# A change to a kernel

A Trainium2 kernel in raw Bass for eight cores. Each change is traced through the code before it is run; then its result is given, and at the end why.

## The inputs

From the reference program:

~~~python
kernel_name = 'mk_decoder_postln_d1_seqx_r4_13d3c4'
~~~

The reference program's inputs, by name, type and shape, before any split over the cores:

~~~text
x: float32 [4, 1024, 256]
ctx_1024: float32 [4, 154, 256]
L0_attn_A_log: float32 [64]
L0_attn_B: float32 [64, 256]
L0_attn_C: float32 [256, 64]
L0_attn_D: float32 [256]
L0_attn_delta: float32 [256]
L0_attn_gamma: float32 [256]
L0_attn_beta: float32 [256]
L0_attn_freq_align: float32 [256]
L0_attn_reward: float32 [256]
L0_xattn_Wq: float32 [256, 256]
L0_xattn_Wkv: float32 [256, 512]
L0_xattn_Wout: float32 [256, 256]
L0_xattn_bout: float32 [256]
L0_ffn_w1_w: float32 [1024, 256]
L0_ffn_w1_s: float32 [1024]
L0_ffn_w2_w: float32 [1024, 256]
L0_ffn_w2_s: float32 [1024]
L0_ffn_h1_w: float32 [1024, 1024]
L0_ffn_h1_s: float32 [1024]
L0_ffn_h2_w: float32 [1024, 1024]
L0_ffn_h2_s: float32 [1024]
L0_ffn_w3_w: float32 [256, 1024]
L0_ffn_w3_s: float32 [256]
~~~

## The kernel

This version passes the check below. Parts that the changes do not touch are left out, as marked.

~~~python
import numpy as np
from collections import namedtuple
from contextlib import ExitStack
import concourse.bass as bass
from concourse import mybir
ALU = mybir.AluOpType
ACT = mybir.ActivationFunctionType
AX_X = mybir.AxisListType.X
F32 = mybir.dt.float32
F32R = mybir.dt.float32r
BF16 = mybir.dt.bfloat16
I32 = mybir.dt.int32
# ... lines 13 to 15 left out
B, L, D = 4, 1024, 256
# ... lines 17 to 20 left out
NS = 64
HD = D // 2
M = 154
H, DH = 16, 16
# ... lines 25 to 27 left out
KP = 1184
KT = 10
CK = KP - L
KE = CK + L // 2
TAIL_PAD = CK - P
TAIL = KEYS - P * (KT - 1)
# ... lines 34 to 58 left out
TR = 16 * len(TERMS)
# ... lines 60 to 67 left out
class Area:
# ... lines 69 to 77 left out
    def split(self, name, shape):
        high = self.take(name + "_high", [P] + shape, F32R)
        first = self.next
        low = self.take(name + "_low", [P] + shape, F32R)
        return high, low, Area(self.nc, first).take(name + "_raw", [P] + shape)
def dtype_size(dtype):
    return 2 if dtype == BF16 else 4
def split_low(eng, high, low, raw):
    return eng.tensor_tensor(low, raw, high.bitcast(F32), ALU.subtract)
def convolution(nc, m, a, sem):
    C, QT = 32, 4
    CD = D // QT
    BANKS = 4
# ... lines 91 to 192 left out
    def times_c(v, r):
        bank = P_BANK[r]
        sums = m.ps[:, bank:bank + 2, :].rearrange("p b (t s d) -> p s d (b t)", t=NT // 2, s=2)
        for s in range(2):
            c = cta[:, CD * s:CD * s + CD].unsqueeze(2).to_broadcast([P, CD, NT])
            last = v.tensor_tensor(CP[:, r, s], sums[:, s], c, ALU.mult)
# ... lines 199 to 204 left out
    def sync(sp):
# ... lines 206 to 221 left out
        for rows, first in zip(m.K, (0, CK)):
            for o in range(MASKED, MR):
                sp.dma_start(rows[o:o + 1, :, :], m.one_rows[:, first:first + rows.shape[2]]).then_inc(m.one_ld, 16)
    def gpsimd(gp):
# ... lines 226 to 241 left out
        gp.memset(m.c[2][:, :, M:CK], 0.0).then_inc(pool, 1)
# ... lines 243 to 259 left out
        gp.memset(m.one_rows[:, M:CK], 0.0).then_inc(m.ones, 1)
# ... lines 261 to 268 left out
            to = m.select[:, 0, part, :, DH * t:DH * (t + run)].rearrange("p h (r d) -> p h r d", r=run)
            gp.tensor_copy(to, heads.unsqueeze(2).to_broadcast([P, HG, run, DH])).then_inc(m.sel_rd, 1)
        for t, run in TERM_RUNS:
            for part in range(run):
                gp.tensor_copy(m.select[:, 1, part, :, DH * (t + part):DH * (t + part + 1)], heads).then_inc(m.sel_rd, 1)
        gp.wait_ge(w_ld, 64)
        raw = m.c[2]
        gp.tensor_copy(raw[:, :, CK:].rearrange("p k (r n) -> p k r n", r=HG - 1),
                       raw[:, :, P:CK].unsqueeze(2).to_broadcast([P, 2, HG - 1, TAIL_PAD])).then_inc(pool, 1)
        for n, (high, low, raw) in enumerate((m.w, m.c)):
            gp.wait_ge(w_hi, n + 1)
            split_low(gp, high[:, :, :], low[:, :, :], raw[:, :, :]).then_inc(m.wsp, 2)
        gp.wait_ge(m.y_ad, 4)
        for rows, name, cols, first, to, n in ((m.K[0], "key_mask_rows", KP, L, 0, CK), (m.K[0], "key_mask_rows", KP, 0, CK, KE - CK),
                                               (m.K[1], "key_mask_rows", KP, KE - CK, 0, KP - KE), (m.Q, "tile_rows", OWN, 0, 0, OWN)):
            src = bass.AP(a[name].tensor, first, [[cols, NO], [0, H], [1, n]])
            gp.dma_start(rows[TR:MASKED, :, to:to + n], src).then_inc(m.fixed_ld, 16)
    def scalar(act):
        for g in range(QT):
            act.dma_start(dg[C * g:C * g + C, :, :],
                          a["conv_rows"][:, CD * g:CD * g + CD].partition_broadcast(C)).then_inc(dg_ld, 16)
        act.wait_ge(par, 16)
        act.activation(e_col[:, :], column(A_COL), ACT.Exp).then_inc(a_dn, 1)
        act.activation(e_row[:, :], column(A_ROW, NS), ACT.Exp).then_inc(a_dn, 1)
        act.wait_ge(io, 4)
        act.wait_ge(v_dn, 2)
        act.activation(window[:, 0:C], down_row[:, :], ACT.Exp, scale=z_col[:, 0:1]).then_inc(a_dn, 1)
        for r in range(QT):
            rows = slice(C * r, C * r + C)
            act.activation(prev[rows, :], z_row[rows, :], ACT.Exp, scale=to_end[rows, r:r + 1]).then_inc(a_dn, 1)
        act.activation(whole[:, :], up_row[:, C - 1:P - 1:C], ACT.Exp, scale=z_col[:, 0:1]).then_inc(a_dn, 1)
        act.activation(decay[:, :], column(OWN_LAG, 3), ACT.Exp, scale=z_col[:, 0:1]).then_inc(a_dn, 1)
        act.activation(carried[:, :], up_row[:, 0:C], ACT.Exp, scale=z_col[:, 0:1]).then_inc(a_dn, 1)
        for r in range(QT):
            act.wait_ge(xc_mm, r + 1)
            act.activation(XC[:, :, NT * r:NT * r + NT], m.ps[:, XC_BANK + r, :].rearrange("p (t d) -> p d t", t=NT),
                           ACT.Copy).then_inc(xc_cp, 1)
        act.wait_ge(sp_dn, 3)
        tile_sums, states = CP[:, QT - 1], SR[:, 0]
        for o, col in ((0, SECOND), (1, FIRST)):
            act.activation(states[:, :, :, o::2], tile_sums[:, :, :, 1 - o::2], ACT.Copy,
                           scale=column(col)).then_inc(sx, 1)
        act.wait_ge(s1_mm, 1)
        to, of = by_chunk(slice(0, 2))
        act.activation(to, of, ACT.Copy).then_inc(s1_cp, 1)
        act.wait_ge(w_ld, 64)
        for n, (high, low, raw) in enumerate((m.w, m.c)):
            if n:
                act.wait_ge(pool, 18)
            act.activation(high[:, :, :], raw[:, :, :], ACT.Copy).then_inc(w_hi, 1)
        for b in (1, 3):
            to, of = conv_out(b)
            act.wait_ge(y_mm, b + 1)
            act.activation(to, of, ACT.Copy).then_inc(y_ac, 1)
        act.wait_ge(pool, 3)
        act.activation(table[:, :], m.eps[:, 0:1], ACT.Sqrt)
        act.wait_ge(m.wo_ld, 32)
        act.activation(m.wo[0][:, :, :], m.wo[2][:, :, :], ACT.Copy).then_inc(w_hi, 1)
        def deviation(r, g):
            sl = slice(GT * g, GT * g + GT)
            act.wait_ge(ln_v[r], GT * g + GT)
            act.activation(sd[:, r, sl], mv[:, r, sl, 1], ACT.Sqrt, bias=m.eps[:, 0:1]).then_inc(ln_s[r], 1)
        def normalise(g):
            act.wait_ge(sh_rd, g + 1)
            for t in range(GT * g, GT * g + GT):
                act.activation(m.x1[:, t, :], Y[:, t, :], ACT.Identity,
                               scale=rs[:, 1, t:t + 1], bias=shift[:, t:t + 1]).then_inc(x1_rd, 1)
        def high(i):
            kt, tg = i % 2, i // 2
            act.wait_ge(tr, i + 1)
            act.activation(m.x1h[:, kt, 512 * tg:512 * tg + 512], m.ps[:, i, :], ACT.Copy).then_inc(tr_h, 1)
# ... lines 340 to 352 stand in the diff
        v.wait_ge(a_dn, 2)
        v.tensor_scalar(z_col[:, :], e_col[:, :], column(DELTA), -1.0, ALU.mult, ALU.mult).then_inc(v_dn, 1)
        v.tensor_scalar(z_row[:, :], e_row[:, :], column(DELTA), -1.0, ALU.mult, ALU.mult).then_inc(v_dn, 1)
        v.tensor_tensor(cta[:, :], column(C_COLS, HD), column(FA_COLS, HD), ALU.mult).then_inc(v_dn, 1)
        v.wait_ge(pool, 4)
        v.tensor_reduce(same[:, :], m.ident[:, :].rearrange("p (g l) -> p l g", g=QT), AX_X, ALU.add).then_inc(v_dn, 1)
        v.wait_ge(dg_ld, 16 * QT)
        v.tensor_tensor(dfa[:, :], dg[:, D_ROW, :], dg[:, FA_ROW, :], ALU.mult).then_inc(v_dn, 1)
        for o, col in ((0, FIRST), (1, SECOND)):
            v.tensor_scalar(reward2[:, :, o], dg[:, REWARD, :], column(col), None, ALU.mult).then_inc(rw, 1)
        v.wait_ge(v_dn, 5)
        v.tensor_tensor(DD[:, :, :], same[:, :].unsqueeze(1).to_broadcast([P, CD, C]),
                        dfa[:, :].unsqueeze(2).to_broadcast([P, CD, C]), ALU.mult).then_inc(v_dn, 1)
        v.wait_ge(v_dn, 6)
        per = C // BANKS
        for n, bank in enumerate(TZ_BANKS):
            v.wait_ge(tz_mm, min(n, 2) + 1)
            ls = slice(per * bank, per * bank + per)
            v.tensor_tensor(TZ[:, :, ls], m.ps[:, bank, :].rearrange("p (l d) -> p d l", l=per), DD[:, :, ls],
                            ALU.add).then_inc(tz_cp, 1)
        own, other, pair = (decay[:, i:i + 1] for i in range(3))
        def step(out, state, by, add):
            return v.scalar_tensor_tensor(out.rearrange("p s d t -> p (s d t)"), state.rearrange("p s d t -> p (s d t)"),
                                          by, add.rearrange("p s d t -> p (s d t)"), ALU.mult, ALU.add)
        for r in range(2):
            v.wait_ge(part_mm, r + 1)
            times_c(v, r).then_inc(part_rd, 1)
        v.wait_ge(a_dn, 10)
        v.wait_ge(part_rd, 2)
        step(CP[:, 1], CP[:, 0], whole[:, 0:1], CP[:, 1]).then_inc(sp_dn, 1)
        for r in range(2, QT):
            v.wait_ge(part_mm, r + 1)
            times_c(v, r).then_inc(part_rd, 1)
            v.wait_ge(part_rd, r + 1)
            v.wait_ge(sp_dn, r - 1)
            step(CP[:, r], CP[:, r - 1], whole[:, 0:1], CP[:, r]).then_inc(sp_dn, 1)
        v.wait_ge(sp_dn, 3)
        pairs = "p s d j -> p (s d) j"
        ce, r0, rj, cs = (x.rearrange(pairs) for x in (CP[:, QT - 1], R0[:, :, :, :], R[:, :, :, :], SR[:, 0]))
        v.tensor_scalar(r0, ce[:, :, 0::2], other, None, ALU.mult).then_inc(sv, 1)
        v.wait_ge(sv, 1)
        v.scalar_tensor_tensor(rj, ce[:, :, 1::2], own, r0, ALU.mult, ALU.add).then_inc(sv, 1)
        for j in range(1, 3):
            v.wait_ge(sv, 1 + j)
            v.scalar_tensor_tensor(rj[:, :, j], rj[:, :, j - 1], pair, rj[:, :, j], ALU.mult, ALU.add).then_inc(sv, 1)
        v.wait_ge(sv, 4)
        v.wait_ge(sx, 2)
        for o, by in ((0, own), (1, other)):
            v.scalar_tensor_tensor(cs[:, :, 2 + o::2], rj[:, :, 0:3], by, cs[:, :, 2 + o::2], ALU.mult,
                                   ALU.add).then_inc(cs_rd, 1)
        v.wait_ge(cs_rd, 2)
        for r in range(1, QT):
            step(SR[:, r], SR[:, 0], whole[:, r - 1:r], CP[:, r - 1]).then_inc(cs_rd, 1)
        v.wait_ge(s1_mm, 1)
        to, of = by_chunk(slice(2, BANKS))
        v.tensor_copy(to, of).then_inc(s1_cp, 1)
        v.wait_ge(ln_ld, 16)
        v.wait_ge(x_ld, 16)
        v.tensor_tensor(XB[:, :, :], X[:, :, :], ln_rows[:, 1, :].unsqueeze(1).to_broadcast([P, NT, D]),
                        ALU.add).then_inc(xb_rd, 1)
        for b in (0, 2):
            to, of = conv_out(b)
            v.wait_ge(y_mm, b + 1)
            v.tensor_copy(to, of).then_inc(y_ad, 2)
        v.wait_ge(y_ad, BANKS)
        v.wait_ge(y_ac, 2)
        def statistics(r, g):
            for t in range(GT * g, GT * g + GT):
                v.bn_stats(stats[:, r, t, :], Y[:, t, :]).then_inc(st_rd[r], 1)
            for t in range(GT * g, GT * g + GT):
# ... lines 423 to 457 left out
    def tensor(pe):
# ... lines 459 to 466 left out
        for i in range(C):
            for g in range(QT):
                h = g // 2
                l = (i + C // BANKS * h) % C
                half, first = slice(NS * h, NS * h + NS), CD * (l % (C // BANKS))
                mm = nc.tensor.matmul(m.ps[C * g:C * g + C, l // (C // BANKS), first:first + CD],
                                      window[half, C - 1 - l:2 * C - 1 - l], cta[half, CD * (g % 2):CD * (g % 2) + CD],
# ... lines 474 to 481 left out
                                      X[rows, :, CD * g:CD * g + CD], start=True, stop=True, tile_position=(C * r, C * g))
            mm.then_inc(xc_mm, 1)
        def part_sums(first):
            for h, tg in ((0, 0), (1, 1), (0, 1), (1, 0)):
                for r in range(first, first + 2):
                    rows = slice(C * r, C * r + C)
                    mm = nc.tensor.matmul(m.ps[NS * h:NS * h + NS, P_BANK[r] + tg, :], prev[rows, :],
                                          X[rows, 4 * tg:4 * tg + 4, HD * h:HD * h + HD], start=True, stop=True,
                                          tile_position=(C * r, NS * h))
                    if (h, tg) == (1, 0):
                        mm.then_inc(part_mm, 1)
        pe.wait_ge(a_dn, 7)
        pe.wait_ge(tz_cp, BANKS)
        part_sums(0)
        pe.wait_ge(xc_cp, QT)
        part_sums(2)
        pe.wait_ge(part_rd, 2)
        for i in range(CD):
            for g in range(QT):
                d, rows = (i + DB * g) % CD, slice(C * g, C * g + C)
                mm = nc.tensor.matmul(m.ps[rows, d // DB, C * (d % DB):C * (d % DB) + C], TZ[rows, d, :], XC[rows, d, :],
                                      start=True, stop=True, tile_position=(C * g, C * g))
        mm.then_inc(s1_mm, 1)
        pe.wait_ge(cs_rd, 2)
        pe.wait_ge(part_rd, 4)
        pe.wait_ge(a_dn, 10)
        for r in range(QT):
            pe.wait_ge(cs_rd, 2 + r)
            for g in (0, 2, 1, 3):
                half = slice(NS * (g // 2), NS * (g // 2) + NS)
                mm = nc.tensor.matmul(m.ps[C * r:C * r + C, Y_BANK + g, :], carried[half, :],
                                      SR[half, r, g % 2].rearrange("p d t -> p (d t)"),
                                      start=True, stop=False, skip_group_check=True, tile_position=(NS * (g // 2), C * r))
        mm.then_inc(carry, 1)
        pe.wait_ge(carry, 1)
        pe.wait_ge(s1_cp, 2)
        pe.wait_ge(rw, 2)
        for g in range(QT):
            row = C * g
            nc.tensor.matmul(m.ps[0:C, Y_BANK + g, :].rearrange("p (d t) -> p d t", t=NT)[:, :, 0:2],
                             m.ident[row:row + 1, row:row + C], reward2[row:row + 1, :, :],
                             start=False, stop=False, skip_group_check=True, tile_position=(row, 0))
        for r in range(QT):
            for g in range(QT):
                rows = slice(C * g, C * g + C)
                mm = nc.tensor.matmul(m.ps[C * r:C * r + C, Y_BANK + g, :], m.ident[rows, rows],
                                      S1[rows, :, NT * r:NT * r + NT], start=False, stop=True,
                                      skip_group_check=True, tile_position=(C * g, C * r))
                if r == QT - 1:
                    mm.then_inc(y_mm, 1)
    def keep_busy(pe, count):
        for _ in range(count):
            nc.tensor.matmul(m.ps[:, 3, :], m.ident_bf[:, :], m.mask[:, 0:512], start=True, stop=True)
    def transposes(pe, tg):
        pe.wait_ge(pool, 9)
        pe.wait_ge(x1_rd, 4 * tg + 4)
        for i in range(2 * tg, 2 * tg + 2):
            kt = i % 2
            for j in range(4):
                mm = nc.tensor.transpose(m.ps[:, i, P * j:P * j + P],
                                         m.x1[:, 4 * tg + j, P * kt:P * kt + P], m.ident[:, :])
            mm.then_inc(tr, 1)
    m.pool, m.w_hi = pool, w_hi
    m.y_ac = y_ac
    return dict(sync=sync, gpsimd=gpsimd, scalar=scalar, vector=vector, tensor=tensor, transposes=transposes, keep_busy=keep_busy)
def projections(nc, m, a, sem):
    big = Area(nc, m.arena)
    parts = big.take("parts", [P, 8, 3, 512], BF16)
    Unit = namedtuple("Unit", "kind mt first cols slot bank")
    c0, k0, qa0 = Unit("c", 0, 0, CK, 0, 4), Unit("k", 0, 0, 512, 1, 4), Unit("q", 0, 0, 256, 2, 5)
    c1, k1, qa1 = Unit("c", 1, 0, CK, 3, 5), Unit("k", 1, 0, 512, 4, 0), Unit("q", 1, 0, 256, 5, 1)
# ... lines 553 to 560 stand in the diff
    s1 = sem("part1_taken_off")
    p2 = sem("part2_ready")
    s2 = sem("part2_taken_off")
    p3 = sem("part3_ready")
    wr = [sem(f"parts_written_{n}") for n in range(6)]
    def done(unit, order):
        return order.index(unit) + 1
    def part(unit, i):
        return parts[:, unit.slot, i, unit.first % 512:unit.first % 512 + unit.cols]
    def bank(unit):
        return m.ps[:, unit.bank, 0:unit.cols]
    def scale(unit):
        return DH ** -0.5 if unit.kind == "q" else 1.0
    turns = [("v", NT), ("v", NT + 1), ("v", 0), ("v", 1), ("c", 0), ("k", 0), ("qa", 0), ("c", 1), ("k", 1), ("qa", 1)]
    turns += [(kind, h) for h in (2, 3) for kind in ("c", "k", "qa")]
    turns += [(kind, h) for h in range(2) for kind in ("qb", "kl")]
    turns += [(kind, h) for h in range(2, HG) for kind in ("qb", "kl")] + [("v", t) for t in range(2, NT)]
    turn_mm = sem("turn_done")
    turn_cp = sem("turn_copied")
    m.turn_cp, m.turns = turn_cp, len(turns)
    m.p3, m.parts_by_pe = p3, len(BY_PE)
    m.writes = list(zip(wr, (32, 16, 16, 32, 16, 16)))
    m.pool_steps = 14 + HG
    def turn_bank(n):
        return 6 + n % 2
    def sync(sp):
        def write(dram, k0, unit, cols, n):
            sp.dma_start(dram[unit.mt].rearrange("t p l -> p t l")[:, :, k0:k0 + cols],
                         parts[:, unit.slot, :, 0:cols]).then_inc(wr[n], 16)
        def load_keys(g, half, n, count):
            sp.wait_ge(wr[n], 16 * count)
            rows, dram = m.K[half], m.k_dram[half]
            cols = rows.shape[2]
            for part, (t, run) in enumerate(TERM_RUNS):
                source = (g // 2 * 3 + part) * P * cols + HG * (g % 2) * cols
                src = bass.AP(dram.tensor, source, [[0, run], [H // 2 * cols, DH], [1, HG * cols]])
                sp.dma_start(rows[DH * t:DH * (t + run), HG * g:HG * g + HG, :], src).then_inc(m.qk_ld[g - 1], 16)
        def load_queries(g, n):
            sp.wait_ge(wr[n], 16)
            for t, run in TERM_RUNS:
                to = m.Q[DH * t:DH * (t + run), HG * g:HG * g + HG, :]
                src = bass.AP(m.q_dram.tensor, g // 2 * 3 * P * OWN + HG * (g % 2) * OWN,
                              [[H // 2 * OWN, DH * run], [OWN, HG], [1, OWN]])
                sp.dma_start(to, src).then_inc(m.qk_ld[g - 1], 16)
        sp.wait_ge(p3, done(c0, BY_PE))
        write(m.k_dram[0], 0, c0, CK, 0)
# ... lines 607 to 629 stand in the diff
        gp.wait_ge(m.w_hi, 3)
        split_low(gp, m.wo[0][:, :, :], m.wo[1][:, :, :], m.wo[2][:, :, :]).then_inc(m.wosp, 2)
    def first_part(act, unit):
        act.wait_ge(qk_mm, done(unit, PROJECTED))
        act.activation(part(unit, 0), bank(unit), ACT.Copy, scale=scale(unit)).then_inc(p1, 1)
    def second_part(act, unit):
        act.wait_ge(s1, done(unit, BY_PE))
        act.activation(part(unit, 1), bank(unit), ACT.Copy, scale=scale(unit)).then_inc(p2, 1)
    def third_part(act, unit):
        act.wait_ge(s2, done(unit, BY_PE))
        act.activation(part(unit, 2), bank(unit), ACT.Copy, scale=scale(unit)).then_inc(p3, 1)
    def turn_copy(act, n):
        kind, i = turns[n]
        b = turn_bank(n)
        act.wait_ge(turn_mm, n + 1)
        if kind == "v" and i <= NT:
            copy = act.activation(m.V[:, i, :, 0:DH], m.ps[:, b, 0:D].rearrange("p (h d) -> p h d", h=H), ACT.Copy)
        elif kind == "v":
            act.wait_ge(m.pool, m.pool_steps)
            for h in range(HG):
                copy = act.activation(m.VT[32 * h:32 * h + TAIL, :, 32 * h:32 * h + DH],
                                      m.ps[32 * h:32 * h + TAIL, b, 0:D].rearrange("p (g h d) -> p h g d", g=NG, h=HG)[:, h],
                                      ACT.Copy)
        else:
            rows, first, cols = {"c": (m.K[0], 0, CK), "k": (m.K[0], CK, 512), "kl": (m.K[1], 0, 512),
                                 "qa": (m.Q, 0, 256), "qb": (m.Q, 256, 256)}[kind]
            copy = act.activation(rows[0:TR, i, first:first + cols], m.ps[0:TR, b, 0:cols], ACT.Copy)
        copy.then_inc(turn_cp, 1)
    def context_parts(act, i):
        (first_part, second_part, third_part)[i](act, c0)
        (first_part, second_part, third_part)[i](act, c1)
# ... lines 661 to 666 stand in the diff
        turn_copy(act, 6)
        turn_copy(act, 7)
        first_part(act, qb0)
        first_part(act, kl0)
        turn_copy(act, 8)
        turn_copy(act, 9)
        second_part(act, qb0)
        second_part(act, kl0)
        for n in range(10, 13):
            turn_copy(act, n)
        third_part(act, qb0)
# ... lines 678 to 693 stand in the diff
            turn_copy(act, n)
        second_part(act, qb1)
        second_part(act, kl1)
        for n in range(26, 28):
            turn_copy(act, n)
        third_part(act, qb1)
        third_part(act, kl1)
    def moving(unit, kt):
        if unit.kind == "q":
            j = unit.first // P
            return [x[:, kt, :].rearrange("p (j o l) -> p j o l", o=2, l=P)[:, j:j + 2, 0, :] for x in (m.x1h, m.x1l)]
        return [x[:, kt, unit.first:unit.first + unit.cols] for x in ((ch, cl) if unit.kind == "c" else (m.x1h, m.x1l))]
    def project(pe, unit):
        w0 = (0 if unit.kind == "q" else D) + P * unit.mt
        for kt in range(2):
            xh, xl = moving(unit, kt)
            for i, (wt, xt) in enumerate(((wh, xl), (wl, xh), (wh, xh))):
                mm = nc.tensor.matmul(bank(unit), wt[:, kt, w0:w0 + P], xt, start=(kt == 0 and i == 0),
                                      stop=(kt == 1 and i == 2))
        mm.then_inc(qk_mm, 1)
    def take_off(pe, unit, i):
        pe.wait_ge((p1, p2)[i], done(unit, CAST))
        nc.tensor.matmul(bank(unit), m.minus[:, int(unit.kind == "q"), :], part(unit, i), start=False, stop=True,
                         skip_group_check=True).then_inc((s1, s2)[i], 1)
    def value_tile(b, t):
        high, low = (w[:, :, 2 * D:3 * D] for w in (wh, wl))
        x, c = ((m.x1h, m.x1l), slice(P * t, P * t + P)) if t < NT else ((ch, cl), slice(0, P) if t == NT else slice(P, None))
        for i, (kt, wt, xt) in enumerate((kt, wt, xt) for kt in range(2)
                                         for wt, xt in ((high, x[1]), (low, x[0]), (high, x[0]))):
            mm = nc.tensor.matmul(m.ps[:, b, 0:D], xt[:, kt, c], wt[:, kt, :], start=(i == 0), stop=(i == 5))
        return mm
    def select(pe, b, kind, h):
        unit = {"c": c0, "k": k0, "qa": qa0, "qb": qb0, "kl": kl0}[kind]
        pe.wait_ge(p3, done(unit, BY_PE))
        for i in range(3):
            mm = nc.tensor.matmul(m.ps[0:TR, b, 0:unit.cols], m.select[:, int(unit.kind == "q"), i, h, :], part(unit, i),
                                  start=(i == 0), stop=(i == 2))
        return mm
    def turn(pe, first, last):
        for n in range(first, last):
            kind, i = turns[n]
            if n >= 2:
                pe.wait_ge(turn_cp, n - 1)
            (value_tile(turn_bank(n), i) if kind == "v" else select(pe, turn_bank(n), kind, i)).then_inc(turn_mm, 1)
    m.turn, m.take_off, m.k1, m.qa1, m.qb1, m.kl1, m.qb0, m.kl0 = turn, take_off, k1, qa1, qb1, kl1, qb0, kl0
    def context(pe):
        pe.wait_ge(m.wsp, 4)
        pe.wait_ge(m.y_ad, 4)
        pe.wait_ge(m.y_ac, 2)
        project(pe, c0)
        project(pe, c1)
        turn(pe, 0, 2)
        pe.wait_ge(m.ones, NO + 5)
        for i in range(2):
            take_off(pe, c0, i)
            take_off(pe, c1, i)
    def first_half(pe):
        pe.wait_ge(m.tr_l, 2)
        pe.wait_ge(p3, done(c1, BY_PE))
        project(pe, k0)
        project(pe, qa0)
        turn(pe, 2, 4)
        for unit in (k0, qa0):
            take_off(pe, unit, 0)
        project(pe, k1)
        project(pe, qa1)
# ... lines 760 to 767 stand in the diff
        turn(pe, 8, 10)
    def last_units(pe):
        pe.wait_ge(p3, done(qa1, BY_PE))
        project(pe, qb1)
        project(pe, kl1)
    m.last_units = last_units
    return dict(sync=sync, gpsimd=gpsimd, scalar=scalar, context=context, first_half=first_half, second_half=second_half)
def score_plan():
    own = [(kt, P, P * (kt // 2)) for kt in range(NT)]
    return own[0:6] + [(NT, P, 0), (NT + 1, TAIL, 0)] + own[6:]
def key_column(kt):
    return CK + P * kt if kt < NT else P * (kt - NT)
def keys(m, rows, head, first, n):
    tile = m.K[first // KE]
    first -= KE * (first // KE)
    return tile[0:rows, head, first:first + n]
def max_plan():
    units = []
    for h in range(HG):
        units += [(h, [(0, 0, CK, 256), (256, 0, 0, M)], slice(0, 1), 0, 1, 256 + M, 256),
                  (h, [(0, 1, CK, 512)], slice(1, 2), 0, 1, 512, 0),
                  (h, [(0, 2, CK, 512)], slice(2, 3), 0, 1, 512, None),
                  (h, [(0, 2, CK + 512, 256), (256, 2, 0, M)], slice(2, 3), 1, 1, 256 + M, 256),
                  (h, [(0, 3, CK, 512)], slice(3, 4), 0, 1, 512, None),
                  (h, [(0, 3, CK + 512, 512)], slice(3, 4), 1, 1, 512, 0),
                  (h, [(0, 1, 0, M), (M, 3, 0, M)], slice(1, 4, 2), 2, 2, M, None)]
    return units
def attention(nc, m, a, sem):
    RPS = 3
    AHEAD = 2
    Q, V, VT, mxp = m.Q, m.V, m.VT, m.mxp
    area = Area(nc, m.attention_work)
    OT = area.take("out_transposed", [P, 512])
    rc = area.take("denominator_inverse", [P, NO, HG])
    negm = area.take("minus_max", [P, HG * NO])
    rst = area.take("minus_max_rest", [P, HG * NO])
    M3 = area.take("minus_max_parts", [P, 3, HG * NO], BF16)
    MT = area.take("minus_max_rows", [3 * HG * NO, P], BF16)
    m.low_bits = area.take("low_halves", [P, len(WEIGHT_PIECES)])
    m.scales = area.take("ffn_scales", [P, len(SCALED), 8])
    m.late_work = area.next
    PR = area.take("probabilities", [P, RPS, 2, 2, 512])
    masked = [m.x1[:, t, :].bitcast(BF16) for t in (1, 3)]
    assert area.next <= m.end
    m.weights = {}
    weights = Area(nc, m.arena)
    for name, kts, cols in WEIGHTS:
        first = weights.next
        rounded = weights.take(name + "_rounded", [P, kts, cols], F32R)
        m.weights[name] = (rounded, Area(nc, first).take(name + "_raw", [P, kts, cols]))
    done_heads = Area(nc, m.K_address)
    m.oh = done_heads.take("attention_t_high", [P, 2, OWN], F32R)
    m.ol = done_heads.take("attention_t_low", [P, 2, OWN], F32R)
    m.ol_end = done_heads.next
    mr = [sem(f"max_rows_loaded_{n}") for n in range(NG)]
    rows_mm = sem("first_max_rows_turned")
    nat = sem("max_scores_done")
    red = sem("max_bank_read")
    mx = sem("max_chain")
    mt_tr = sem("max_rows_transposed")
    mt_rd = sem("max_rows_ready")
    s_mm = sem("score_pair_done")
    e_dn = sem("exp_pair_done")
    k_dn = sem("pair_masked")
    p_dn = sem("pv_step_done")
    o_cp = sem("pv_bank_read")
    ot_tr = sem("out_transposed_back")
    r_dn = sem("inverse_ready")
    o_rd = sem("out_ready")
    turn = sem("waits_carried")
# ... lines 838 to 913 left out
    def scalar(act):
# ... lines 915 to 917 left out
        for n in range(28, 30):
            m.turn_copy(act, n)
# ... lines 920 to 1070 left out
    def tensor(pe):
        def unit(n, u):
# ... lines 1073 to 1076 left out
            for col, i, k0, kn in pieces:
                mm = nc.tensor.matmul(m.ps[:, bank, col:col + kn], Q[0:MASKED, HG * n + h, P * i:P * i + P],
                                      keys(m, MASKED, HG * n + h, k0, kn), start=True, stop=True)
            mm.then_inc(nat, 1)
        def first_max_rows():
            pe.wait_ge(mx, 5)
            for h in range(HG):
                for i in range(NO):
                    mm = nc.tensor.matmul(m.ps[TR:MR, 2 + h, P * i:P * i + P], m.first_rows[:, NO * h + i, 0:MR - TR],
                                          m.ident_bf[:, :], start=True, stop=True, tile_position=(0, TR))
                if h % 2:
                    mm.then_inc(rows_mm, 1)
        def max_rows(n):
            pe.wait_ge(mx, n * 5 + 5)
            pe.wait_ge(m.turn_cp, m.turns)
            if n >= 2:
                pe.wait_ge(o_rd, n - 1)
            nc.tensor.transpose(m.ps[0:3 * HG * NO, 7, 0:P // 2].bitcast(BF16),
                                M3[:, :, :].rearrange("p a b -> p (a b)"), m.ident_bf[:, :]).then_inc(mt_tr, 1)
        def scores(n, si, pr):
            kt, rows, off = steps[si]
            if n == 0 and si == 0:
                pe.wait_ge(mr[0], pr + 1)
            if n and si == 0 and pr == 0:
                pe.wait_ge(mr[n], 16)
            u = 2 * (n * NSP + si) + pr
            b0 = 2 + 2 * (u % 2)
            if rows < P and pr == 1:
                return
            if u >= 2:
                pe.wait_ge(e_dn, u - 1)
            if rows < P:
                pe.sem_inc(turn, 1)
                for h in range(HG):
                    mm = nc.tensor.matmul(m.ps[32 * h:32 * h + 32, b0, :], keys(m, MR, HG * n + h, key_column(kt), 32),
                                          Q[:, HG * n + h, :], start=True, stop=True, tile_position=(0, 32 * h))
                mm.then_inc(s_mm, 2)
                return
            for j in range(2):
                mm = nc.tensor.matmul(m.ps[:, b0 + j, off:512], keys(m, MR, HG * n + 2 * pr + j, key_column(kt), P),
                                      Q[:, HG * n + 2 * pr + j, off:512], start=True, stop=True)
            mm.then_inc(s_mm, 1)
        def pv(n, si):
            kt, rows, off = steps[si]
            gs = n * NSP + si
            pe.wait_ge(e_dn, 2 * gs + 2)
            if kt < NT and kt % 2 == 0:
                pe.wait_ge(k_dn, n * NT + kt + 2)
            if kt == 0:
                pe.wait_ge(*((o_cp, n) if n else (m.p3, m.parts_by_pe)))
            if rows < P:
                nc.tensor.matmul(m.ps[:, 6, :], VT[:, n, :], PR[:, gs % RPS, 0, 0, :],
                                 start=False, stop=(si == NSP - 1)).then_inc(p_dn, 1)
                return
            for h in range(HG):
                mm = nc.tensor.matmul(m.ps[32 * h:32 * h + 32, 6, off:512], V[:, kt, HG * n + h, :],
                                      PR[:, gs % RPS, h // 2, h % 2, off:512],
                                      start=(kt == 0), stop=(si == NSP - 1), tile_position=(0, 32 * h))
            mm.then_inc(p_dn, 1)
        pe.wait_ge(m.pool, 18)
        pe.wait_ge(m.fixed_ld, 64)
        pe.wait_ge(m.one_ld, 96)
        for h in range(HG):
            pe.wait_ge(m.turn_cp, 7 + 3 * h)
            unit(0, 2 * h)
            unit(0, 2 * h + 1)
            if h < 2:
                for each in (m.qb0, m.kl0):
                    m.take_off(pe, each, h)
                m.turn(pe, 10 + 3 * h, 13 + 3 * h)
            else:
                m.turn(pe, 16 + 2 * (h - 2), 18 + 2 * (h - 2))
        for h in range(HG):
            pe.wait_ge(m.turn_cp, 18 + 2 * h)
            for u in range(2 * HG + 5 * h, 2 * HG + 5 * h + 5):
# ... lines 1152 to 1159 stand in the diff
            for each in (m.qb1, m.kl1):
                m.take_off(pe, each, i)
            m.turn(pe, 24 + 2 * i, 26 + 2 * i)
        first_max_rows()
        pe.wait_ge(m.p3, m.parts_by_pe)
        pe.wait_ge(m.qk_ld[0], LOADS)
        first_scores = [(si, pr) for si in range(AHEAD) for pr in range(2)]
        for u in range(FRONT):
            unit(1, u)
            if u in (1, 2):
                m.turn(pe, 27 + u, 28 + u)
            if u >= FRONT - len(first_scores):
                scores(0, *first_scores[u - FRONT + len(first_scores)])
        pe.wait_ge(red, NU + FRONT)
        for n in range(NG):
            for slot in range(SLOTS):
                si, part = slot // 3, slot % 3
                if part == 1:
                    pv(n, si)
                elif si + AHEAD < NSP:
                    scores(n, si + AHEAD, part // 2)
                elif n + 1 < NG:
                    scores(n + 1, si + AHEAD - NSP, part // 2)
                for ahead, u in units_at(n, slot):
                    if u == 0:
                        pe.wait_ge(m.qk_ld[ahead - 1], LOADS)
                    unit(ahead, u)
                if slot == normalise_slot - 1 and n:
                    out_rows(pe, n - 1, slice(0, NO), 7, n - 1)
                if slot == rows_slot(n) and n + 1 < NG:
                    max_rows(n + 1)
                if (n, slot) == (HALF_OUT[0], 3 * HALF_OUT[1] - 1):
                    pe.wait_ge(o_rd, 2)
                    pe.wait_ge(red, NG * NU)
                    transposed_out(pe, 0, 0, range(NO))
    return dict(sync=sync, gpsimd=gpsimd, scalar=scalar, vector=vector, tensor=tensor)
def output_and_ffn(nc, m, a, out, sem):
    w1, w2, h1, h2, w3 = (m.weights[name] for name, *_ in WEIGHTS)
    rows, work = Area(nc, m.ol_end), Area(nc, m.late_work)
    gate = rows.split("gated", [8, OWN])
    gel1 = rows.split("gelu1", [8, OWN])
    gel2 = gate
    assert rows.next <= m.attention_work
    z = work.take("x2", [P, NO, D])
    xh = work.take("x2_t_high", [P, 2, OWN], F32R)
    xl = work.take("x2_t_low", [P, 2, OWN], F32R)
    y = work.take("out_rows", [P, NO, D])
    stats = work.take("ln_stats_d", [P, 2, NO, 6])
    mv = work.take("ln_mean_var_d", [P, 2, NO, 2])
    sd = work.take("ln_sd_d", [P, 2, NO])
    rs = work.take("ln_rs_d", [P, 2, NO])
    shift = work.take("ln_minus_mean_rs_d", [P, NO])
    table = work.take("table_loads", [P, 4])
    ones = work.take("ones", [P, 1])
    low_max = work.take("low_halves_layer_max", [P, len(LAYERS)])
    low_any = work.take("low_any", [P, len(LAYERS)])
    needed = work.take("low_needed", [1, len(LAYERS)], I32)
    assert work.next <= m.end
    s1, s2, s3, s4 = (m.scales[:, i, :] for i in range(len(SCALED)))
    s5 = m.bout
    wh, wl, _ = m.wo
    oh, ol = m.oh, m.ol
    pj = sem("projected")
    z_r = sem("x2_sum_ready")
    bs = sem("ln_stats_ready_d")
    ba = sem("ln_variance_ready_d")
    sq = sem("ln_sd_ready_d")
    rr = sem("ln_rs_and_shift_ready_d")
    x2r = sem("x2_02_ready")
    x2rv = sem("x2_13_ready")
# ... lines 1230 to 1290 left out
    def gpsimd(gp):
        for ready, done, (high, low, raw) in ((hh_r, hl_r, gate), (yh_r, yl_r, gel1), (gh_r, gl_r, gel2)):
            for mt in range(7):
                gp.wait_ge(ready, mt + 1)
                split_low(gp, high[:, mt, :], low[:, mt, :], raw[:, mt, :]).then_inc(done, 1)
# ... lines 1296 to 1298 left out
    def scalar(act):
        def load_table(i, function):
            act.activation(table[:, i:i + 1], m.eps[:, 0:1], function)
        def deviation(r, half, j):
            act.wait_ge(ba, NO * r + 2 * j + 2)
            act.activation(sd[:, r, half], mv[:, r, half, 1], ACT.Sqrt, bias=m.eps[:, 0:1]).then_inc(sq, 1)
# ... lines 1305 to 1309 left out
        for j, half in enumerate(HALVES):
            deviation(0, half, j)
# ... lines 1312 to 1320 left out
        def high(mt):
            act.wait_ge(h_r, mt + 1)
            act.activation(gate[0][:, mt, :], gate[2][:, mt, :], ACT.Copy).then_inc(hh_r, 1)
        for mt in range(8):
# ... lines 1325 to 1327 left out
            if mt:
                high(mt - 1)
        high(7)
# ... lines 1331 to 1340 left out
        for j, half in enumerate(HALVES):
            deviation(1, half, j)
        act.wait_ge(rr, 4 + 2)
        act.activation(y[:, 0, :], y[:, 0, :], ACT.Identity, scale=rs[:, 1, 0:1], bias=shift[:, 0:1]).then_inc(o_r0, 1)
    def vector(v):
# ... lines 1346 to 1354 left out
        def tile_statistics(r, src, half):
            for t in range(half.start, half.stop):
                v.bn_stats(stats[:, r, t, :], src[:, t, :]).then_inc(bs, 1)
        def variances(r, half):
            for t in range(half.start, half.stop):
                v.wait_ge(bs, NO * r + t + 1)
                v.bn_aggr(mv[:, r, t, :], stats[:, r, t, :]).then_inc(ba, 1)
        def inverse(r, half, j):
            v.wait_ge(sq, 2 * r + j + 1)
            v.reciprocal(rs[:, r, half], sd[:, r, half]).then_inc(rr, 1)
            v.wait_ge(rr, 4 * r + 2 * j + 1)
        def shifts(r, half):
            v.scalar_tensor_tensor(shift[:, half], mv[:, r, half, 0], -1.0, rs[:, r, half], ALU.mult,
                                   ALU.mult).then_inc(rr, 1)
        def last_low(high, low, raw, ready, done):
            v.wait_ge(ready, 8)
            v.wait_ge(done, 7)
            split_low(v, high[:, 7, :], low[:, 7, :], raw[:, 7, :]).then_inc(done, 1)
        v.wait_ge(m.p_dn, m.p_steps)
        v.memset(ones[:, :], 1.0).then_inc(one_r, 1)
        for j, half in enumerate(HALVES):
            m.normalise(v, NG - 1, half, ROWS_BANK[j], NG - 1 + j)
# ... lines 1377 to 1382 left out
        for j, half in enumerate(HALVES):
            v.wait_ge(pj, j + 1)
            bank = PROJECT_BANK + 2 * j
            v.tensor_tensor(z[:, half, :], m.ps[:, bank:bank + 2, 0:D], x1[:, half, :], ALU.add).then_inc(z_r, 1)
            v.wait_ge(z_r, j + 1)
            if j == 0:
                tile_statistics(0, z, half)
                variances(0, half)
# ... lines 1391 to 1396 left out
        def normal(t, r, rows, done):
            v.tensor_scalar(rows[:, t, :], rows[:, t, :], mv[:, r, t, 0:1], rs[:, r, t:t + 1], ALU.subtract,
                            ALU.mult).then_inc(done, 1)
# ... lines 1400 to 1451 left out
    def tensor(pe):
# ... lines 1453 to 1460 left out
        def products(w, xs, exact):
            high, low = xs
            return [(w[0], low), (w[0], high)] if exact else [(w[1], low.bitcast(F32)), (w[1], high.bitcast(F32))]
# ... lines 1464 to 1481 left out
        for j, half in enumerate(HALVES):
            m.out_rows(pe, NG - 1, half, ROWS_BANK[j], NG - 1 + j)
        for q in range(2, NO):
            project(q, 0, range(3))
        for j, half in enumerate(HALVES):
            pe.wait_ge(m.o_rd, NG + j)
            m.transposed_out(pe, 1, O_BANK[j], range(half.start, half.stop))
# ... lines 1489 to 1522 left out
        def hidden(w, xs, banks, ready, free, exact, done, after):
# ... lines 1524 to 1531 left out
            for mt in range(8):
# ... lines 1533 to 1538 left out
                mm.then_inc(done, 1)
# ... lines 1540 to 1566 left out
def build(nc, a, out):
    m = Mem()
    with ExitStack() as st:
        def sem(name):
            return st.enter_context(nc.semaphore(name))
        m.ps = st.enter_context(nc.psum_tensor("psum", [P, 8, 512], F32))
# ... lines 1573 to 1597 left out
        m.k_dram = [nc.dram_tensor(f"k_scratch_{n}", [2, 3, P, cols], BF16).ap() for n, cols in enumerate((KE, KP - KE))]
# ... lines 1599 to 1620 left out
        def _(pe):
            conv["tensor"](pe)
            proj["context"](pe)
# ... lines 1624 to 1655 left out
def kernel(**inputs):
# ... lines 1657 to 1664 left out
    for h in range(2):
        half = slice(NS * h, NS * h + NS)
        params[half, C_COLS:C_COLS + HD] = c_t[:, HD * h:HD * h + HD]
        params[half, FA_COLS:FA_COLS + HD] = fa[HD * h:HD * h + HD]
# ... lines 1669 to 1703 left out
    for core in range(NCORES):
        y[core // 2, :, core % 2] = r.results[core]["out"].reshape(NO, P, D)
    return y.reshape(B, L, D)
~~~

## The check

Each version is built for the chip and then run in the instruction-level simulator with its race detector on. The run must end, and the outputs must be finite and agree with the reference within bounds. A version can fail by a data race, a semaphore race, a deadlock, NaN or inf, wrong values, a read of memory that it has not written, or a refusal by the build. The simulator fills memory that was never written with NaN and refuses most reads of bytes that still belong to an earlier tile.

## Change 1, to the kernel above

~~~diff
--- before.py
+++ after.py
@@ -340,13 +340,13 @@
         def load_exp_table(act):
             act.activation(table[:, :], m.eps[:, 0:1], ACT.Exp)
         m.load_exp_table = load_exp_table
-        context, half, copy = m.context_parts, m.first_half_parts, m.turn_copy
+        context, half, more, copy = m.context_parts, m.first_half_parts, m.second_channels_parts, m.turn_copy
         for step, *args in ((deviation, 0, 0), (deviation, 0, 1), (context, act, 0), (deviation, 1, 0), (context, act, 1),
                             (deviation, 1, 1), (normalise, 0), (normalise, 1), (context, act, 2), (copy, act, 0),
                             (deviation, 0, 2), (deviation, 0, 3), (high, 0), (high, 1), (copy, act, 1), (deviation, 1, 2),
                             (half, act, 0), (deviation, 1, 3), (normalise, 2), (normalise, 3), (half, act, 1),
-                            (copy, act, 2), (high, 2), (high, 3), (copy, act, 3), (half, act, 2), (copy, act, 4),
-                            (copy, act, 5)):
+                            (copy, act, 2), (high, 2), (high, 3), (more, act, 0), (half, act, 2), (copy, act, 3),
+                            (more, act, 1), (copy, act, 4), (copy, act, 5), (more, act, 2)):
             step(*args)
     def vector(v):
         v.wait_ge(par, 16)
@@ -553,8 +553,8 @@
     qb0, kl0 = Unit("q", 0, 256, 256, 2, 2), Unit("k", 0, 512, 512, 6, 3)
     qb1, kl1 = Unit("q", 1, 256, 256, 5, 1), Unit("k", 1, 512, 512, 7, 0)
     PROJECTED = (c0, c1, k0, qa0, k1, qa1, qb0, kl0, qb1, kl1)
-    CAST = (c0, c1, k0, qa0, qb0, kl0, k1, qa1, qb1, kl1)
-    BY_PE = (c0, c1, k0, qa0, qb0, kl0, k1, qa1, qb1, kl1)
+    CAST = (c0, c1, k0, qa0, k1, qa1, qb0, kl0, qb1, kl1)
+    BY_PE = (c0, c1, k0, qa0, k1, qa1, qb0, kl0, qb1, kl1)
     (wh, wl, _), (ch, cl, _) = m.w, m.c
     qk_mm = sem("qk_matmul_done")
     p1 = sem("part1_ready")
@@ -607,23 +607,23 @@
         sp.wait_ge(p3, done(k0, BY_PE))
         write(m.k_dram[0], CK, k0, 512, 0)
         load_keys(1, 0, 0, 2)
+        write(m.k_dram[0], 0, c1, CK, 3)
+        sp.wait_ge(p3, done(k1, BY_PE))
+        write(m.k_dram[0], CK, k1, 512, 3)
         sp.wait_ge(p3, done(qb0, BY_PE))
         write(m.q_dram, 0, qb0, 512, 1)
         sp.wait_ge(p3, done(kl0, BY_PE))
         write(m.k_dram[1], 0, kl0, 512, 2)
-        write(m.k_dram[0], 0, c1, CK, 3)
+        load_keys(2, 0, 3, 2)
         load_queries(1, 1)
         load_keys(1, 1, 2, 1)
-        sp.wait_ge(p3, done(k1, BY_PE))
-        write(m.k_dram[0], CK, k1, 512, 3)
-        load_keys(2, 0, 3, 2)
+        load_keys(3, 0, 3, 2)
         sp.wait_ge(p3, done(qb1, BY_PE))
         write(m.q_dram, 0, qb1, 512, 4)
         sp.wait_ge(p3, done(kl1, BY_PE))
         write(m.k_dram[1], 0, kl1, 512, 5)
         load_queries(2, 4)
         load_keys(2, 1, 5, 1)
-        load_keys(3, 0, 3, 2)
         load_queries(3, 4)
         load_keys(3, 1, 5, 1)
     def gpsimd(gp):
@@ -661,6 +661,10 @@
     def first_half_parts(act, i):
         (first_part, second_part, third_part)[i](act, k0)
         (first_part, second_part, third_part)[i](act, qa0)
+    def second_channels_parts(act, i):
+        (first_part, second_part, third_part)[i](act, k1)
+        (first_part, second_part, third_part)[i](act, qa1)
+    m.second_channels_parts = second_channels_parts
     m.context_parts, m.first_half_parts, m.turn_copy = context_parts, first_half_parts, turn_copy
     def scalar(act):
         m.load_exp_table(act)
@@ -678,16 +682,10 @@
         third_part(act, kl0)
         for n in range(13, 20):
             turn_copy(act, n)
-        first_part(act, k1)
-        first_part(act, qa1)
         for n in range(20, 22):
             turn_copy(act, n)
-        second_part(act, k1)
-        second_part(act, qa1)
         for n in range(22, 24):
             turn_copy(act, n)
-        third_part(act, k1)
-        third_part(act, qa1)
         first_part(act, qb1)
         first_part(act, kl1)
         for n in range(24, 26):
@@ -760,8 +758,13 @@
     def second_half(pe):
         for unit in (k0, qa0):
             take_off(pe, unit, 1)
+        for unit in (k1, qa1):
+            take_off(pe, unit, 0)
         pe.wait_ge(m.sel_rd, len(TERM_RUNS) + len(TERMS))
-        turn(pe, 4, 8)
+        turn(pe, 4, 6)
+        for unit in (k1, qa1):
+            take_off(pe, unit, 1)
+        turn(pe, 6, 8)
         pe.wait_ge(m.tr_l, 4)
         project(pe, qb0)
         project(pe, kl0)
@@ -1152,8 +1155,6 @@
                 unit(0, u)
             if h < 2:
                 m.turn(pe, 20 + 2 * h, 22 + 2 * h)
-                for each in (m.k1, m.qa1):
-                    m.take_off(pe, each, h)
             if h == 2:
                 m.last_units(pe)
         for i in range(2):
~~~

### Trace

1. The hunks in order.
 - Conv `scalar` step list: binds `more`. Adds `(more, act, 0)` after `high 3`, `(more, act, 1)` after copy 3 and `(more, act, 2)` after copy 5. Copy 3 now follows `half 2`.
 - `CAST` and `BY_PE`: k1, qa1 move ahead of qb0, kl0. This changes counts on p1, s1, p2, s2 and p3.
 - `sync`: writes of c1 and k1 (`wr[3]`), `load_keys(2,0)` and `load_keys(3,0)` move up.
 - New `second_channels_parts`, stored on `m`.
 - Projection `scalar`: six casts of k1, qa1 removed.
 - `second_half`: take-offs of k1, qa1 added; `turn(4,8)` split into 4..5 and 6..7.
 - Attention `tensor`: the old take-offs of k1, qa1 removed.

2. Do the semaphore positions match the actual order? New positions are c0 1, c1 2, k0 3, qa0 4, k1 5, qa1 6, qb0 7, kl0 8, qb1 9, kl1 10.
 - p1 on ScalarE: context 0, half 0, more 0, then qb0 and kl0 after `turn_copy(7)`, then qb1 and kl1 after copy 23. That gives 1..10 in list order.
 - s1 on TensorE: context, k0/qa0 in `first_half`, k1/qa1 in `second_half`, qb0/kl0 at h = 0, qb1/kl1 in the final `i` loop. The orders agree.
 - p2: half 1, more 1, qb0/kl0 after copy 9, qb1/kl1 after copy 25.
 - s2: k0/qa0, then k1/qa1, both in `second_half`, then qb0/kl0 at h = 1.
 - p3: half 2, more 2, qb0/kl0 after copy 12.
 Each count names the intended unit. `PROJECTED` already had k1 5, qa1 6, and the projections did not move.

3. Can `more 0` block? It waits `qk_mm` 5 and 6. `first_half` issues `project(k1)` and `project(qa1)` after the first take-offs of k0 and qa0, which need p1 = 3 and 4 from half 0, earlier on ScalarE. Before `more 0`, `high(2)` and `high(3)` need tr = 3 and 4. The call site of `transposes(pe, 1)` is left out, but `second_half` itself waits `tr_l` 4, so those transposes must precede its end. Their exact place matters: the new `take_off(k1, 0)` waits p1 >= 5, behind the highs. `second_half` contains no transposes, so they come before it is called. No cycle here.

4. The middle of `second_half`, by hand.
 - `take_off(k0,1)` and `(qa0,1)`: p2 3 and 4, from half 1, give s2 = 4.
 - `take_off(k1,0)` and `(qa1,0)`: p1 5 and 6, from more 0, give s1 = 6.
 - ScalarE: half 2 needs s2 3, 4 and gives p3 = 4. Copy 3 needs `turn_mm` 4, produced by `turn(2,4)`.
 - Turn 4 needs `turn_cp` 3 (copy 2) and p3 >= 1. Turn 5 needs `turn_cp` 4 (copy 3) and p3 >= 3. Both are supplied.
 - more 1 needs s1 5, 6, giving p2 = 6, which frees `take_off(k1,1)` and `(qa1,1)`, giving s2 = 6.
 - Copies 4 and 5 need `turn_mm` 5 and 6, issued before those take-offs. more 2 then needs s2 5, 6 and gives p3 = 6.
 - Turns 6 and 7 need `turn_cp` 5 and 6, and p3 4 and 1. Then `tr_l` 4, projections of qb0 and kl0, and turns 8 and 9 with `turn_cp` 7 and 8 from copies 6 and 7, which follow more 2.
 Every wait has a supplier already reached.

5. The later TensorE loops. At h = 0, `turn_cp` 7, then the qb0/kl0 take-offs with p1 7, 8, cast before copy 8. Turn 10 needs `turn_cp` 9. At h = 1, p2 7 and 8 come after copy 9. Turn 16 at h = 2 needs p3 >= 7, cast after copy 12 from s2 7, 8 at h = 1. In the second loop, turns 20..21 and 22..23 are followed by `last_units` at h = 2, which waits p3 >= 6, long met. ScalarE copies 20..23, then needs `qk_mm` 9 and 10 from `last_units`; h = 2 waits `turn_cp` 22 and h = 3 waits 24, both without the qb1 casts. The last take-offs need p1 9, 10, then p2 9, 10 after copy 25; turns 24, 25 are issued before the second take-off. This ends with p3 = 10 = `m.parts_by_pe`.

6. Do banks 0 and 1 stay intact for the accumulation? k1 is in bank 0 and qa1 in bank 1. The take-offs use `start=False`; the Trainium skill's PSUM page says another first matmul in the same bank × quadrant would clear the written bits. Between projection and the second take-off, TensorE writes transposes for tg 1 to banks 2 and 3, the second take-offs of k0 and qa0 to banks 4 and 5, and turns to 6 and 7. None touches 0 or 1. ScalarE reads alternate with TensorE through p1, s1, p2, s2. The next printed writer, `project(qb1)` into bank 1 and kl1 into bank 0, waits p3 >= 6, meaning both third parts were read. The removed attention take-offs carried only p1/p2 waits; the bank formula of `unit` is left out, and those banks are now free sooner, not later.

7. Could earlier writes to `parts` hit live data? Slots 4 and 5 cover bytes 12288 to 18432 of `m.arena`. What convolution data lies there is left out. At `more 0`, ScalarE has passed `sh_rd` 4 and `high(3)`; tr = 4 comes after `x1_rd` 8, so all normalisation reads of Y, mv, rs and shift are complete and ordered. The later dummy Exp write to `table` remains from that phase, and its address is not printed. No printed overlap remains.

8. The DMA order. c1 is written after p3 >= 3, which covers its position 2. k1 waits 5. The q write of slot 2, 512 columns, waits 7 and so includes qa0 (4); that of slot 5 waits 9 and includes qa1 (6). `load_keys(2,0)` and `(3,0)` wait `wr[3]` >= 32, exactly the two full increments of c1 and k1. The Trainium skill's DMA page requires the completion semaphore rather than queue order for a dependent DMA, and this wait is that. Group 1 reads the mt = 0 half of `k_dram[0]`, while c1 and k1 write mt = 1: disjoint. Their destinations, heads 8..15 of `m.K[0]` rows 0..TR, now land earlier. Turn copies write only heads 0..3, and group 1 heads 4..7. The mask DMAs write other rows of the same heads, already after `y_ad` 4. `qk_ld` is awaited only at the full `LOADS`, and per-group totals are unchanged.

9. Names and operands: `m.second_channels_parts` is set while `projections` is being built, beside `m.context_parts`, which is fetched the same way in the emitted `scalar`. The casts and matmuls have unchanged shapes and engines; `m.minus` is ready since the `m.ones` wait in `context`.

10. Weighing: no fault is met. The riskiest new access is the k1/qa1 take-off inside `second_half` against the split turns, a deadlock candidate closed by `(more, act, 1)` standing after `(more, act, 0)` and before `(more, act, 2)`. The residual doubt is in hidden waits with fixed p3 counts and in the layout of the arena. The forecast is a pass.

Verdict before the run: it passes the check (chance of passing: 87 in 100).

### Result

The version passed the check. It also gave the right result on a Trainium2 chip.

## Why change 1 passed

A near version failed with a data race:

~~~text
RaceCondition: Single-core race (core 0)
WRITE(parts_110) without proper synchronization with prior op READ(parts_110) that updates parts_written_3 to 32, but this WRITE only waited on parts_written_3 >= 0. The prior op is SDMA packets on HWDGE queue of SP (qSPDynamicHW) engines 0,1,2,3,4,5,6,7,8,9,10,11,12,13,14,15 (#21 on engine 0).
Prior Instruction I-188 :  SP DMACopy wait:S[part3_ready]>=5 out=[dt.bfloat16@k_scratch_0_set+258208:[[672, 128], [86016, 3], [1, 512]]] in=[dt.bfloat16@parts_110_set+6144:[[12288, 128], [512, 3], [1, 512]]] queue=qSPDynamicHW mode=Copy oob_is_err=True cce_op=AluOpType.bypass single_packet=False ant_dge_precooked=True  update:S[parts_written_3]+=16
[cut]
~~~

From that version to this one:

~~~diff
--- before.py
+++ after.py
@@ -683,6 +683,4 @@
         for n in range(13, 20):
             turn_copy(act, n)
-        first_part(act, k1)
-        first_part(act, qa1)
         for n in range(20, 22):
             turn_copy(act, n)
~~~

The move is safe only if the casts of k1 and qa1 are moved, not copied. The store `write(m.k_dram[0], CK, k1, 512, 3)` reads slot 4 of `parts` after `sp.wait_ge(p3, done(k1, BY_PE))`, which is now 5. No printed ScalarE line waits on `wr[3]`, so a cast into slot 4 at the old place, after copies 13 to 19, is unordered with that store. The removal of `first_part(act, k1)` after copies 13 to 19 closes this: each part of slot 4 is then written once, before p3 reaches 5.

The near version kept that cast and the one of qa1. Its message names the store waiting `part3_ready>=5`, reading `parts_110` from element 6144. That is slot 4, as 4 × 3 × 512 = 6144. The late write waited only on `parts_written_3 >= 0`. The printed part of the message does not name the writer. The two removed casts are the only difference from the version that passed, and of the two only `first_part(act, k1)` writes slot 4, so that is the writer; its only wait, `qk_mm` 5, was met long before. It would also have stored what the take-offs left in bank 0, and the two extra p1 counts would have let the qb1 take-offs start early (not run).

The rule comes from the message and the code: a buffer that an SP store reads may be rewritten by ScalarE only after a wait that shows the store complete. Before the change the same cast stood there, but once, ahead of the k1 store, which waited for the third part.

The trace in hindsight. Step 2 with step 4 decides the order: counts 5 and 6 belong to k1 and qa1 on p1, s1, p2, s2 and p3, and each wait has an earlier supplier. Step 1 counted six removed casts, yet no later step tested a cast left behind against the store of slot 4; step 8 checked only that the store follows the casts. That was the nearest real risk. Steps 3, 6 and 7 rested partly on left-out lines: the call of `transposes(pe, 1)`, the banks of `unit`, and what else lies in the arena. The result settles these for the race detector, and the chip run gave correct output.

To carry over. When casts into a DMA source buffer are moved earlier together with the store that reads it, check that no old copy of a cast remains after the store without a wait on the store's completion semaphore, and recount the shared ready semaphores.
